# Per-sample Gram products with whole-chunk PSUM evacuation split between ScalarE and VectorE

A Trainium2 kernel in raw Bass, reviewed for correctness before it was run.

## The reference

~~~python
import numpy as np
import jax
import jax.numpy as jnp
def _softmax(x, axis=-1):
    return jax.nn.softmax(x, axis=axis)
def _gelu(x):
    return jax.nn.gelu(x, approximate=True)
def _silu(x):
    return jax.nn.silu(x)
def _sigmoid(x):
    return jax.nn.sigmoid(x)
def _layernorm(x, axis=-1, eps=1e-05):
    m = jnp.mean(x, axis=axis, keepdims=True)
    v = jnp.var(x, axis=axis, keepdims=True)
    return (x - m) / jnp.sqrt(v + eps)
def _scatter_add(tgt, idx, src, axis=0):
    return tgt.at[idx].add(src)
def _segment_sum(src, seg, n):
    return jax.ops.segment_sum(src, seg, n)
kernel_name = 'mk_dlrm_tower_d1_rec_r8_6635b7'
def setup_inputs(seed: int=0):
    np.random.seed(seed)
    _w = jnp.asarray
    def _rec_inputs():
        import jax
        import jax.numpy as jnp
        _tk = jax.random.key(seed)
        ids = jnp.stack([jax.random.randint(jax.random.fold_in(_tk, 200 + f), (2048,), 0, v, jnp.int32) for f, v in enumerate([125000, 1000, 12500, 12500, 12500, 1000, 12500, 1250, 1000, 12500, 1250, 1250, 1000, 1000, 1000, 1250, 12500, 12500, 12500, 1250, 1250, 1000, 1250, 1250, 1000, 1000])], axis=1)
        tbl_0 = 0.05 * jax.random.normal(jax.random.fold_in(_tk, 500 + 0), (125000, 128), jnp.float32)
        tbl_1 = 0.05 * jax.random.normal(jax.random.fold_in(_tk, 500 + 1), (1000, 128), jnp.float32)
        tbl_2 = 0.05 * jax.random.normal(jax.random.fold_in(_tk, 500 + 2), (12500, 128), jnp.float32)
        tbl_3 = 0.05 * jax.random.normal(jax.random.fold_in(_tk, 500 + 3), (12500, 128), jnp.float32)
        tbl_4 = 0.05 * jax.random.normal(jax.random.fold_in(_tk, 500 + 4), (12500, 128), jnp.float32)
        tbl_5 = 0.05 * jax.random.normal(jax.random.fold_in(_tk, 500 + 5), (1000, 128), jnp.float32)
        tbl_6 = 0.05 * jax.random.normal(jax.random.fold_in(_tk, 500 + 6), (12500, 128), jnp.float32)
        tbl_7 = 0.05 * jax.random.normal(jax.random.fold_in(_tk, 500 + 7), (1250, 128), jnp.float32)
        tbl_8 = 0.05 * jax.random.normal(jax.random.fold_in(_tk, 500 + 8), (1000, 128), jnp.float32)
        tbl_9 = 0.05 * jax.random.normal(jax.random.fold_in(_tk, 500 + 9), (12500, 128), jnp.float32)
        tbl_10 = 0.05 * jax.random.normal(jax.random.fold_in(_tk, 500 + 10), (1250, 128), jnp.float32)
        tbl_11 = 0.05 * jax.random.normal(jax.random.fold_in(_tk, 500 + 11), (1250, 128), jnp.float32)
        tbl_12 = 0.05 * jax.random.normal(jax.random.fold_in(_tk, 500 + 12), (1000, 128), jnp.float32)
        tbl_13 = 0.05 * jax.random.normal(jax.random.fold_in(_tk, 500 + 13), (1000, 128), jnp.float32)
        tbl_14 = 0.05 * jax.random.normal(jax.random.fold_in(_tk, 500 + 14), (1000, 128), jnp.float32)
        tbl_15 = 0.05 * jax.random.normal(jax.random.fold_in(_tk, 500 + 15), (1250, 128), jnp.float32)
        tbl_16 = 0.05 * jax.random.normal(jax.random.fold_in(_tk, 500 + 16), (12500, 128), jnp.float32)
        tbl_17 = 0.05 * jax.random.normal(jax.random.fold_in(_tk, 500 + 17), (12500, 128), jnp.float32)
        tbl_18 = 0.05 * jax.random.normal(jax.random.fold_in(_tk, 500 + 18), (12500, 128), jnp.float32)
        tbl_19 = 0.05 * jax.random.normal(jax.random.fold_in(_tk, 500 + 19), (1250, 128), jnp.float32)
        tbl_20 = 0.05 * jax.random.normal(jax.random.fold_in(_tk, 500 + 20), (1250, 128), jnp.float32)
        tbl_21 = 0.05 * jax.random.normal(jax.random.fold_in(_tk, 500 + 21), (1000, 128), jnp.float32)
        tbl_22 = 0.05 * jax.random.normal(jax.random.fold_in(_tk, 500 + 22), (1250, 128), jnp.float32)
        tbl_23 = 0.05 * jax.random.normal(jax.random.fold_in(_tk, 500 + 23), (1250, 128), jnp.float32)
        tbl_24 = 0.05 * jax.random.normal(jax.random.fold_in(_tk, 500 + 24), (1000, 128), jnp.float32)
        tbl_25 = 0.05 * jax.random.normal(jax.random.fold_in(_tk, 500 + 25), (1000, 128), jnp.float32)
        _rk = jax.random.fold_in(_tk, 7)
        r_dense_x = -0.000514642 + 1.00011 * jax.random.normal(jax.random.fold_in(_rk, 101), (2048, 128), jnp.float32)
        W_top1 = 0.0456912 * jax.random.normal(jax.random.fold_in(_tk, 801), (479, 512), jnp.float32)
        W_top2 = 0.0441942 * jax.random.normal(jax.random.fold_in(_tk, 802), (512, 256), jnp.float32)
        W_top3 = 0.0625 * jax.random.normal(jax.random.fold_in(_tk, 803), (256, 1), jnp.float32)
        b_top1 = jnp.zeros((512,), jnp.float32)
        b_top2 = jnp.zeros((256,), jnp.float32)
        return (r_dense_x, ids, tbl_0, tbl_1, tbl_2, tbl_3, tbl_4, tbl_5, tbl_6, tbl_7, tbl_8, tbl_9, tbl_10, tbl_11, tbl_12, tbl_13, tbl_14, tbl_15, tbl_16, tbl_17, tbl_18, tbl_19, tbl_20, tbl_21, tbl_22, tbl_23, tbl_24, tbl_25, W_top1, b_top1, W_top2, b_top2, W_top3)
    r_dense_x, ids, tbl_0, tbl_1, tbl_2, tbl_3, tbl_4, tbl_5, tbl_6, tbl_7, tbl_8, tbl_9, tbl_10, tbl_11, tbl_12, tbl_13, tbl_14, tbl_15, tbl_16, tbl_17, tbl_18, tbl_19, tbl_20, tbl_21, tbl_22, tbl_23, tbl_24, tbl_25, W_top1, b_top1, W_top2, b_top2, W_top3 = _rec_inputs()
    def _L0_rec_setup():
        import jax, jax.numpy as jnp
        import numpy as np
        F = 26
        D = 128
        B = 2048
        _TRIU_I, _TRIU_J = np.triu_indices(F + 1, k=1)
        _TRIU_I = jnp.asarray(_TRIU_I)
        _TRIU_J = jnp.asarray(_TRIU_J)
        key = jax.random.key(seed)
        k1, k2 = jax.random.split(key)
        sparse_x = jax.random.normal(k1, (B, F, D), dtype=jnp.float32)
        dense_x = jax.random.normal(k2, (B, D), dtype=jnp.float32)
        return {'sparse_x': sparse_x, 'dense_x': dense_x}
    _L0_rec_all = _L0_rec_setup()
    _L0_rec_in = {k: v for k, v in _L0_rec_all.items() if k in ()}
    del _L0_rec_all
    return {'r_dense_x': r_dense_x, 'ids': ids, 'tbl_0': tbl_0, 'tbl_1': tbl_1, 'tbl_2': tbl_2, 'tbl_3': tbl_3, 'tbl_4': tbl_4, 'tbl_5': tbl_5, 'tbl_6': tbl_6, 'tbl_7': tbl_7, 'tbl_8': tbl_8, 'tbl_9': tbl_9, 'tbl_10': tbl_10, 'tbl_11': tbl_11, 'tbl_12': tbl_12, 'tbl_13': tbl_13, 'tbl_14': tbl_14, 'tbl_15': tbl_15, 'tbl_16': tbl_16, 'tbl_17': tbl_17, 'tbl_18': tbl_18, 'tbl_19': tbl_19, 'tbl_20': tbl_20, 'tbl_21': tbl_21, 'tbl_22': tbl_22, 'tbl_23': tbl_23, 'tbl_24': tbl_24, 'tbl_25': tbl_25, 'W_top1': W_top1, 'b_top1': b_top1, 'W_top2': W_top2, 'b_top2': b_top2, 'W_top3': W_top3}
def reference(r_dense_x, ids, tbl_0, tbl_1, tbl_2, tbl_3, tbl_4, tbl_5, tbl_6, tbl_7, tbl_8, tbl_9, tbl_10, tbl_11, tbl_12, tbl_13, tbl_14, tbl_15, tbl_16, tbl_17, tbl_18, tbl_19, tbl_20, tbl_21, tbl_22, tbl_23, tbl_24, tbl_25, W_top1, b_top1, W_top2, b_top2, W_top3):
    import jax
    import jax.numpy as jnp
    def _L0_rec_ref(sparse_x, dense_x):
        import jax, jax.numpy as jnp
        import numpy as np
        F = 26
        D = 128
        B = 2048
        _TRIU_I, _TRIU_J = np.triu_indices(F + 1, k=1)
        _TRIU_I = jnp.asarray(_TRIU_I)
        _TRIU_J = jnp.asarray(_TRIU_J)
        combined = jnp.concatenate([sparse_x, dense_x[:, None, :]], axis=1)
        interact = jnp.einsum('bfd,bgd->bfg', combined, combined)
        return interact[:, _TRIU_I, _TRIU_J]
    e = jnp.stack([tbl_0[ids[:, 0]], tbl_1[ids[:, 1]], tbl_2[ids[:, 2]], tbl_3[ids[:, 3]], tbl_4[ids[:, 4]], tbl_5[ids[:, 5]], tbl_6[ids[:, 6]], tbl_7[ids[:, 7]], tbl_8[ids[:, 8]], tbl_9[ids[:, 9]], tbl_10[ids[:, 10]], tbl_11[ids[:, 11]], tbl_12[ids[:, 12]], tbl_13[ids[:, 13]], tbl_14[ids[:, 14]], tbl_15[ids[:, 15]], tbl_16[ids[:, 16]], tbl_17[ids[:, 17]], tbl_18[ids[:, 18]], tbl_19[ids[:, 19]], tbl_20[ids[:, 20]], tbl_21[ids[:, 21]], tbl_22[ids[:, 22]], tbl_23[ids[:, 23]], tbl_24[ids[:, 24]], tbl_25[ids[:, 25]]], axis=1)
    z = _L0_rec_ref(e, r_dense_x)
    z = z.reshape(z.shape[0], -1)
    h = jnp.concatenate([z, r_dense_x], axis=1)
    h = jnp.maximum(h @ W_top1 + b_top1, 0.0)
    h = jnp.maximum(h @ W_top2 + b_top2, 0.0)
    y = h @ W_top3
    return y
_drawn_inputs = setup_inputs
def setup_inputs(seed=0):
    import zlib
    import numpy as np
    out = dict(_drawn_inputs(seed))
    spreads = {'b_top1': (0.0, 0.1), 'b_top2': (0.0, 0.1)}
    factors = {}
    for name, (base, spread) in spreads.items():
        noise = np.random.default_rng([zlib.crc32(name.encode()), seed]).standard_normal(out[name].shape)
        drawn = base * np.exp(spread * noise) if base else spread * noise
        out[name] = jnp.asarray(drawn.astype(out[name].dtype))
    for name, factor in factors.items():
        out[name] = (out[name] * factor).astype(out[name].dtype)
    return out
~~~

## The kernel before

This version passed the check below.

~~~python
from contextlib import ExitStack
import numpy as np
import concourse.bass as bass
from concourse import mybir
P = 128
B = 2048
D = 128
NF = 27
DENSE = 26
QUAD = 32
SPG = P // QUAD
GROUPS = P // SPG
TILES = B // P
BT = 4
NB = TILES // BT
SB = BT * P
ONEHOT = [1, 5, 8, 12, 13, 14, 21, 24, 25]
GATHERED = [f for f in range(26) if f not in ONEHOT]
NG = len(GATHERED)
NO = len(ONEHOT)
OH_ROWS = 1000
OH_K = 8
OH_P = OH_ROWS // OH_K
OH_SPLIT = 112
TCH = 4
TF = (NG + TCH - 1) // TCH
GC = 4
CG = GROUPS // GC
GS = 2
IDB = 3
IR, IW = 3, 172
NS = 4
NX = 2
NA = NO - NX
ND = 1 + NO - NS
COLUMN_OF = GATHERED + ONEHOT[NA:] + ONEHOT[NO - NS:NA] + [DENSE] + ONEHOT[:NO - NS]
NPAIR = NF * (NF - 1) // 2
HALF = (NF - 1) // 2
TOP = NF - HALF
PITCH = NF + HALF
ZK = 3
ZP = NPAIR // ZK
H1, H2 = 512, 256
M1, M2 = H1 // P, H2 // P
F32 = mybir.dt.float32
F32R = mybir.dt.float32r
I32 = mybir.dt.int32
ALU = mybir.AluOpType
ACT = mybir.ActivationFunctionType
JOBS = [(b, 0, SB) for b in range(NB - 1)] + [(NB - 1, 0, 2 * P), (NB - 1, 2 * P, 3 * P)]
TAIL_JOB = (NB - 1, SB - P, SB)
def pair_order():
    return [(g, (g + k) % NF) for g in range(NF) for k in range(1, HALF + 1)]
def top1_row_order():
    first = {}
    for i in range(NF):
        for j in range(i + 1, NF):
            first[(i, j)] = len(first)
    rows = []
    for a, b in pair_order():
        i, j = sorted((COLUMN_OF[a], COLUMN_OF[b]))
        rows.append(first[(i, j)])
    return rows + list(range(NPAIR, NPAIR + D))
def tile_steps(t):
    b, u = divmod(t, BT)
    last = b == NB - 1
    T = [("T", t, c) for c in range(TF)]
    G = [("G", t, c) for c in range(GC)]
    Z = [("Z", t - 1)]
    PT, PN = [("P", t)], [("P", t + 1)]
    O = [("O", b + 1, m) for m in range(NO)]
    def L(job):
        return [("L", job, 1, m) for m in range(M1)] + [("L", job, 2, m) for m in range(M2)] + [("L", job, 3, 0)]
    J = L(b - 1) if b else []
    N, E = L(NB - 1), L(NB)
    if t == 0:
        A = [("O", 0, m) for m in range(NA)]
        S = [("S", m) for m in range(NA)]
        return (S[0:4] + A[0:1] + S[4:5] + A[1:2] + S[5:6] + T[0:1] + A[2:3] + S[6:7] + T[1:2] + A[3:4] + T[2:3]
                + A[4:5] + T[3:4] + A[5:6] + T[4:5] + A[6:7] + PT + O[0:1] + G)
    if t == TILES - 1:
        return (T[0:1] + N[4:6] + T[1:2] + Z + PT + E[0:4] + T[2:3] + N[6:7] + E[4:6] + T[3:4] + E[6:7] + T[4:5] + G)
    if last and u == 0:
        K = L(b - 2)
        return T[0:2] + K[5:6] + T[2:3] + Z + T[3:4] + K[6:7] + PT + T[4:5] + J[0:2] + G
    if last and u == 1:
        return T[0:2] + J[2:3] + T[2:3] + J[3:4] + T[3:4] + Z + PT + T[4:5] + J[4:5] + G
    if last:
        return T[0:2] + J[5:6] + T[2:3] + Z + T[3:4] + J[6:7] + PT + N[0:2] + T[4:5] + N[2:4] + G
    if b == 0 and u == 1:
        return T[0:2] + O[1:2] + Z + T[2:3] + PT + O[2:3] + T[3:5] + G
    if b == 0 and u == 2:
        return T[0:2] + O[3:4] + Z + T[2:3] + PT + O[4:5] + T[3:5] + G[0:1] + PN + G[1:2] + O[5:6] + G[2:4] + O[6:7]
    if b == 0:
        return T[0:2] + O[7:8] + Z + T[2:3] + O[8:9] + T[3:5] + G
    if u == 0:
        return T[0:2] + O[0:1] + T[2:3] + Z + PT + J[0:1] + T[3:4] + O[1:2] + T[4:5] + J[1:2] + G
    if u == 1:
        return T[0:2] + J[2:3] + T[2:3] + PT + O[2:3] + T[3:4] + J[3:4] + T[4:5] + O[3:4] + Z + G
    if u == 2:
        return (T[0:2] + O[4:5] + Z + T[2:3] + PT + J[4:5] + T[3:5] + G[0:1] + PN + G[1:2] + O[5:6] + G[2:4] + O[6:7])
    if b + 2 == NB:
        return T[0:2] + O[7:8] + Z + T[2:4] + O[8:9] + T[4:5] + G
    return T[0:2] + J[5:6] + T[2:3] + Z + T[3:4] + O[7:8] + T[4:5] + J[6:7] + O[8:9] + G
def beside(step):
    return step[0] == "L" and step[1] >= NB - 2 and (step[3] % 2 == 1 or step[2] == 3)
END = [("Z", TILES - 1)]
TAIL = [("L", 1, m) for m in range(M1)] + [("L", 2, m) for m in range(M2)] + [("L", 3, 0)]
def bank_uses():
    steps = [s for t in range(TILES) for s in tile_steps(t) if s[0] in "ZL"] + END
    return [s for s in steps if not beside(s)], [s for s in steps if beside(s)]
BACK_INDEX, PROD_INDEX = [{s: i for i, s in enumerate(uses)} for uses in bank_uses()]
def onehots_of(t):
    return [s for s in tile_steps(t) if s[0] == "O" and s[1] > 0] if t < TILES else []
def ahead_of(t):
    return {0: OH_K, 1: OH_K, 2: 4, 3: 4}[t % BT] if t >= BT else OH_K
def copies_alone(t):
    return t < BT
def turned_copies(n):
    return max(n - GC * BT, 0)
def order_of(b, m):
    return NO * b + m - NX * (b > 0)
NP = NO * NB - NX
def build(nc, dense_t, ids, ids_t, w1, b1, w2, b2, w3, out, tables):
    with ExitStack() as ctx:
        def sb(name, shape, dt=F32):
            return ctx.enter_context(nc.sbuf_tensor(name, shape, dt))
        def psum(name, shape):
            return ctx.enter_context(nc.psum_tensor(name, shape, F32))
        def sem(name):
            return ctx.enter_context(nc.semaphore(name))
        ct = sb("ct", [P, 2, GROUPS, SPG, QUAD])
        gat = sb("gat", [P, GS, NG, D])
        idx = sb("idx", [P, TILES, NG + NX], I32)
        idb = sb("idb", [P, IDB, IR, IW + 1], I32)
        tab_hi = sb("tab_hi", [P, NO, OH_K, D], F32R)
        tab_lo = sb("tab_lo", [P, NO, OH_K, D], F32R)
        ring = sb("ring", [P, OH_K, IR * IW], F32R)
        oh = sb("oh", [P, 2, ND, SB])
        oh_last = sb("oh_last", [P, NS, SB])
        rowid_i = sb("rowid_i", [P, OH_K], I32)
        rowid = sb("rowid", [P, OH_K])
        ident = sb("ident", [P, P])
        z1_flat = sb("z1", [P, GROUPS * NF])
        z1 = z1_flat[:, :].rearrange("p (g f) -> p g f", f=NF)
        zc = z1_flat[:, 0:NPAIR]
        z2 = sb("z2", [P, NF, PITCH])
        zt = sb("zt", [P, ZK, SB])
        w1z = sb("w1z", [P, ZK, H1])
        w1d = sb("w1d", [P, H1])
        w2s = sb("w2s", [P, M1, H2])
        w3s = sb("w3s", [P, M2])
        b1s = sb("b1s", [P, M1])
        b2s = sb("b2s", [P, M2])
        h1 = sb("h1", [P, M1, SB])
        h2 = sb("h2", [P, M2, SB])
        front = psum("front", [P, 2, TCH, P])
        prod = psum("prod", [P, SB])
        gram = psum("gram", [P, 4, SB])
        back = psum("back", [P, SB])
        tail_banks = [front[:, i, :, :].rearrange("p f s -> p (f s)") for i in range(2)]
        tail_banks += [gram[:, i, :] for i in range(4)]
        tail_banks += [front[:, 0, 1:TCH, :].rearrange("p f s -> p (f s)")]
        ids_in = sem("ids_in")
        id_rows_in = sem("id_rows_in")
        rows_ready = sem("rows_ready")
        spread = sem("spread")
        spread_copied = sem("spread_copied")
        ids_rest_in = sem("ids_rest_in")
        dense_in = [sem(f"dense_in{i}") for i in range(2)]
        gathered = [[sem(f"gathered{i}_{c}") for c in range(TF)] for i in range(GS)]
        idb_in = [sem(f"idb_in{i}") for i in range(IDB)]
        table_in = [sem(f"table_in{m}") for m in range(NO)]
        weights_in = sem("weights_in")
        rowid_made = sem("rowid_made")
        ident_zeroed = sem("ident_zeroed")
        ident_ready = sem("ident_ready")
        rowid_ready = sem("rowid_ready")
        pads_ready = sem("pads_ready")
        hi_ready = sem("hi_ready")
        halves_copied = sem("halves_copied")
        lo_ready = sem("lo_ready")
        transposed = sem("transposed")
        front_free = sem("front_free")
        built = sem("built")
        used = sem("used")
        prod_free = sem("prod_free")
        placed = sem("placed")
        gram_done = sem("gram_done")
        gram_act = sem("gram_act")
        gram_dve = sem("gram_dve")
        z1_turned = sem("z1_turned")
        z2_wrapped = sem("z2_wrapped")
        pairs_ready = sem("pairs_ready")
        back_done = sem("back_done")
        back_free = sem("back_free")
        beside_done = sem("beside_done")
        tail_done = sem("tail_done")
        tail_free = sem("tail_free")
        y_ready = sem("y_ready")
        y_out = sem("y_out")
        def fill_columns(t, c):
            part = (c + TF - 1) % TF if t < BT else c
            return range(part * TCH, min((part + 1) * TCH, NG))
        def extra(t, c):
            return NX if t < BT and c == 0 else 0
        def extra_rows(t, e):
            return oh_last[:, e, t * D:(t + 1) * D]
        def gathers_landed(t, c):
            return sum(len(fill_columns(i, c)) + extra(i, c) for i in range(t % GS, t + 1, GS))
        def raw_table(m):
            if m < 2:
                return gat[0:OH_P, GS - 1, m * OH_K:(m + 1) * OH_K, :].rearrange("p i d -> p (i d)")
            if m < 5:
                return oh[0:OH_P, 1, 2 * (m - 2):2 * (m - 1), :].rearrange("p e s -> p (e s)")
            if m < 6:
                return oh_last[0:OH_P, NX:NX + 2, :].rearrange("p e s -> p (e s)")
            if m < 7:
                return zt[0:OH_P, 0:2, :].rearrange("p k s -> p (k s)")
            return h1[0:OH_P, 2 * (m - 7):2 * (m - 6), :].rearrange("p m s -> p (m s)")
        id_rows = idb[0:NA, 0, :, :].rearrange("p r c -> p (r c)")[:, 0:SB]
        id_rows_f = tab_lo[0:NA, NO - 1, 0:BT, :].rearrange("p k s -> p (k s)")
        pick_row = tab_hi[0:NA, NO - 1, 0:NA, :]
        ids_homes = [h2[:, 0, :], h2[:, 1, :], zt[:, 2, :]]
        def spread_ids(m):
            return gram[:, m % 2, :]
        def table_half(h):
            return gram[0:OH_P, 2 + h, :]
        def gram_bank(n):
            return gram[:, n % 4, 0:CG * 2 * NF].rearrange("p (i f) -> p i f", f=2 * NF)
        def products_home(b, m):
            return oh[:, b % 2, 1 + m, :] if m < NO - NS else oh_last[:, (m + NX - (NO - NS)) % NS, :]
        yrow = h2[0:1, 0, :]
        block = ctx.enter_context(nc.Block())
        @block.sync
        def _(sp):
            def load_idb(n):
                b, m = divmod(n + NX, NO)
                if n >= NA + IDB:
                    sp.wait_ge(built, OH_K * (n - IDB + 1))
                src = ids_t[m:m + 1, b * IR * IW:(b + 1) * IR * IW].rearrange("a (r c) -> a r c", r=IR)
                sp.dma_start(idb[:, n % IDB, :, 0:IW], src.to_broadcast([P, IR, IW])).then_inc(idb_in[n % IDB], 16)
            def load_dense(b):
                sp.dma_start(oh[:, b % 2, 0, :], dense_t[:, b * SB:(b + 1) * SB]).then_inc(dense_in[b % 2], 16)
            def store(job, columns):
                b, lo, hi = columns
                sp.wait_ge(y_ready, job + 1)
                sp.dma_start(out[b * SB + lo:b * SB + hi, :].rearrange("s a -> a s"), yrow[0:1, lo:hi]
                             ).then_inc(y_out, 16)
            sp.dma_start(idx[:, 0, :], ids[:, 0:NG + NX]).then_inc(ids_in, 16)
            sp.dma_start(id_rows, ids_t[0:NA, 0:SB]).then_inc(id_rows_in, 16)
            for m in range(NO):
                src = tables[ONEHOT[m]].rearrange("(p k) d -> p (k d)", k=OH_K)
                for lo, hi in ((0, OH_SPLIT), (OH_SPLIT, OH_P)):
                    sp.dma_start(raw_table(m)[lo:hi, :], src[lo:hi, :]).then_inc(table_in[m], 16)
                if m == 1:
                    sp.dma_start(idx[:, 1:TILES, :], ids[:, NG + NX:].rearrange("p (t f) -> p t f", f=NG + NX)
                                 ).then_inc(ids_rest_in, 16)
            sp.wait_ge(rows_ready, 2)
            for n in range(NA, NA + IDB):
                load_idb(n)
            load_dense(0)
            sp.dma_start(w1z[0:ZP, :, :], w1[0:NPAIR, :].rearrange("(k p) n -> p k n", p=ZP)).then_inc(weights_in, 16)
            sp.dma_start(w1d[:, :], w1[NPAIR:NPAIR + D, :]).then_inc(weights_in, 16)
            sp.dma_start(w2s[:, :, :], w2.rearrange("(k p) n -> p k n", p=P)).then_inc(weights_in, 16)
            with nc.allow_non_contiguous_dma(reason="small vectors, one element per partition"):
                sp.dma_start(w3s[:, :], w3.rearrange("(k p) n -> p (k n)", p=P)).then_inc(weights_in, 16)
                sp.dma_start(b1s[:, :], b1.rearrange("(k p) -> p k", p=P)).then_inc(weights_in, 16)
                sp.dma_start(b2s[:, :], b2.rearrange("(k p) -> p k", p=P)).then_inc(weights_in, 16)
            sp.wait_ge(lo_ready, 5)
            load_dense(1)
            for b in range(NB):
                for m in range(NO):
                    if order_of(b + 1, m) + IDB < NP:
                        load_idb(order_of(b + 1, m) + IDB)
                    if m == 2 and 2 <= b + 1 < NB:
                        sp.wait_ge(back_done, BACK_INDEX[("L", b - 1, 1, M1 - 1)] + 1)
                        sp.wait_ge(placed, BT * b)
                        load_dense(b + 1)
                if b > 0:
                    store(b - 1, JOBS[b - 1])
            for job in range(NB - 1, len(JOBS)):
                store(job, JOBS[job])
            store(len(JOBS), TAIL_JOB)
            sp.wait_ge(y_out, 16 * (len(JOBS) + 1))
        @block.gpsimd
        def _(pool):
            def gather(t):
                if t == GS - 1:
                    pool.wait_ge(lo_ready, 2)
                    pool.nop(nofuse=True)
                if t >= GS:
                    pool.wait_ge(transposed, TF * (t - GS + 1))
                    pool.nop(nofuse=True)
                for c in range(TF):
                    for i in fill_columns(t, c):
                        nc.gpsimd.indirect_dma_start(
                            out=gat[:, t % GS, i, :], out_offset=None, in_=tables[GATHERED[i]][:, :],
                            in_offset=bass.IndirectOffsetOnAxis(ap=idx[:, t, i:i + 1], axis=0),
                        ).then_inc(gathered[t % GS][c], 16)
                    for e, f in enumerate(ONEHOT[NA:NA + extra(t, c)]):
                        nc.gpsimd.indirect_dma_start(
                            out=extra_rows(t, e), out_offset=None, in_=tables[f][:, :],
                            in_offset=bass.IndirectOffsetOnAxis(ap=idx[:, t, NG + e:NG + e + 1], axis=0),
                        ).then_inc(gathered[t % GS][c], 16)
            nc.gpsimd.iota(rowid_i[:, :], pattern=[[1, OH_K]], base=0, channel_multiplier=OH_K).then_inc(rowid_made, 1)
            nc.gpsimd.memset(ident[:, :], 0.0).then_inc(ident_zeroed, 1)
            pool.wait_ge(ident_zeroed, 1)
            nc.gpsimd.affine_select(out=ident[:, :], in_=ident[:, :], compare_op=ALU.not_equal, fill=1.0, base=0,
                                    pattern=[[-1, P]], channel_multiplier=1).then_inc(ident_ready, 1)
            nc.gpsimd.memset(ct[:, :, :, :, NF:QUAD], 0.0).then_inc(pads_ready, 1)
            pool.wait_ge(ids_in, 16)
            pool.nop(nofuse=True)
            gather(0)
            pool.wait_ge(ids_rest_in, 16)
            pool.nop(nofuse=True)
            for t in range(1, TILES):
                gather(t)
        @block.tensor
        def _(pe):
            def transpose_fill(t, c):
                cols = fill_columns(t, c)
                pe.wait_ge(gathered[t % GS][c], 16 * gathers_landed(t, c))
                if TF * t + c >= 2:
                    pe.wait_ge(front_free, TF * t + c - 1)
                for n, col in enumerate(cols):
                    ins = nc.tensor.transpose(front[:, (TF * t + c) % 2, n, :], gat[:, t % GS, col, :], ident[:, :])
                for e in range(extra(t, c)):
                    ins = nc.tensor.transpose(front[:, (TF * t + c) % 2, len(cols) + e, :], extra_rows(t, e), ident[:, :])
                ins.then_inc(transposed, 1)
            def onehot_products(b, m):
                n = order_of(b, m)
                if n == 0:
                    pe.wait_ge(hi_ready, 1)
                    for k in range(OH_K):
                        pe.wait_ge(built, k + 1)
                        nc.tensor.matmul(prod[:, :], tab_hi[0:OH_P, m, k, :], ring[0:OH_P, k, 0:SB],
                                         start=(k == 0), stop=False)
                    pe.wait_ge(lo_ready, 1)
                    for k in range(OH_K):
                        nc.tensor.matmul(prod[:, :], tab_lo[0:OH_P, m, k, :], ring[0:OH_P, k, 0:SB],
                                         start=False, stop=(k == OH_K - 1)).then_inc(used, 1)
                    return
                if b == 0 or (b == 1 and m >= NA):
                    pe.wait_ge(hi_ready, m + 1)
                    pe.wait_ge(lo_ready, m + 1)
                if n > 0:
                    pe.wait_ge(prod_free, n)
                for k in range(OH_K):
                    pe.wait_ge(built, OH_K * n + k + 1)
                    nc.tensor.matmul(prod[:, :], tab_hi[0:OH_P, m, k, :], ring[0:OH_P, k, 0:SB],
                                     start=(k == 0), stop=False)
                    nc.tensor.matmul(prod[:, :], tab_lo[0:OH_P, m, k, :], ring[0:OH_P, k, 0:SB],
                                     start=False, stop=(k == OH_K - 1)).then_inc(used, 1)
            def spread_field(m):
                if m == 0:
                    pe.wait_ge(rows_ready, 2)
                if m >= 2:
                    pe.wait_ge(spread_copied, m - 1)
                nc.tensor.matmul(spread_ids(m), pick_row[:, m, :], id_rows_f, start=True, stop=True).then_inc(spread, 1)
            def gram_chunk(t, c):
                n = GC * t + c
                if n < 4:
                    pe.wait_ge(spread_copied, NA)
                    pe.wait_ge(lo_ready, NO)
                if c == 0:
                    pe.wait_ge(front_free, TF * (t + 1))
                    pe.wait_ge(placed, t + 1)
                    if t == 0:
                        pe.wait_ge(pads_ready, 1)
                if n >= 4:
                    pe.wait_ge(gram_act, n - 3)
                    if turned_copies(n - 3):
                        pe.wait_ge(gram_dve, turned_copies(n - 3))
                for i in range(CG):
                    for h in range(2):
                        two = ct[:, t % 2, c * CG + i, 2 * h:2 * h + 2, :]
                        ins = nc.tensor.matmul(gram_bank(n)[64 * h:64 * (h + 1), i, :].rearrange("p (j f) -> p j f", j=2),
                                               two.rearrange("p j f -> p (j f)"), two[:, :, 0:NF], start=True, stop=True)
                ins.then_inc(gram_done, 1)
            def bank_clear(step):
                if step in PROD_INDEX:
                    pe.wait_ge(prod_free, NP + PROD_INDEX[step])
                elif BACK_INDEX[step] > 0:
                    pe.wait_ge(back_free, BACK_INDEX[step])
            def inputs_ready(job, n):
                if n == 1:
                    b, _, hi = JOBS[job]
                    pe.wait_ge(back_free, BACK_INDEX[("Z", BT * b + hi // P - 1)] + 1)
                    return
                for m in range((M1, M2)[n - 2]):
                    step = ("L", job, n - 1, m)
                    if step in PROD_INDEX:
                        pe.wait_ge(prod_free, NP + PROD_INDEX[step] + 1)
                    else:
                        pe.wait_ge(back_free, BACK_INDEX[step] + 1)
            def turn_pairs(t):
                pe.wait_ge(pairs_ready, t + 1)
                bank_clear(("Z", t))
                for k in range(ZK):
                    ins = nc.tensor.transpose(back[0:ZP, k * P:(k + 1) * P], zc[:, k * ZP:(k + 1) * ZP], ident[:, :])
                ins.then_inc(back_done, 1)
            def dense_part(bank, columns, m):
                b, lo, hi = columns
                nc.tensor.matmul(bank[:, 0:hi - lo], w1d[:, m * P:(m + 1) * P], oh[:, b % 2, 0, lo:hi], start=True, stop=False)
            def layer_block(bank, columns, n, m):
                b, lo, hi = columns
                units = slice(m * P, (m + 1) * P)
                dst = bank[:, 0:hi - lo]
                if n == 1:
                    if columns != TAIL_JOB:
                        dense_part(bank, columns, m)
                    for k in range(ZK):
                        ins = nc.tensor.matmul(dst, w1z[0:ZP, k, units], zt[0:ZP, k, lo:hi],
                                               start=False, stop=(k == ZK - 1))
                elif n == 2:
                    for k in range(M1):
                        ins = nc.tensor.matmul(dst, w2s[:, k, units], h1[:, k, lo:hi], start=(k == 0), stop=(k == M1 - 1))
                else:
                    for k in range(M2):
                        for j in range((hi - lo) // P):
                            ins = nc.tensor.matmul(bank[QUAD * j:QUAD * j + 1, 0:P], w3s[:, k:k + 1],
                                                   h2[:, k, lo + j * P:lo + (j + 1) * P],
                                                   start=(k == 0), stop=(k == M2 - 1))
                return ins
            def layer_step(job, n, m):
                if (job, n, m) == (0, 1, 0):
                    pe.wait_ge(weights_in, 16 * 6)
                bank_clear(("L", job, n, m))
                if m == 0:
                    inputs_ready(job, n)
                if beside(("L", job, n, m)):
                    layer_block(prod, JOBS[job], n, m).then_inc(beside_done, 1)
                else:
                    layer_block(back, JOBS[job], n, m).then_inc(back_done, 1)
            pe.wait_ge(ident_ready, 1)
            for t in range(TILES):
                for kind, *q in tile_steps(t):
                    if kind == "T":
                        transpose_fill(*q)
                    elif kind == "S":
                        spread_field(*q)
                    elif kind == "O":
                        onehot_products(*q)
                    elif kind == "G":
                        gram_chunk(*q)
                    elif kind == "Z":
                        turn_pairs(*q)
                    elif kind == "L":
                        layer_step(*q)
            for m in range(M1):
                if m == 2:
                    pe.wait_ge(gram_act, GC * (TILES - 1) + 2)
                    pe.wait_ge(gram_dve, turned_copies(GC * (TILES - 1) + 2))
                dense_part(tail_banks[m], TAIL_JOB, m)
            turn_pairs(TILES - 1)
            pe.wait_ge(back_free, BACK_INDEX[("Z", TILES - 1)] + 1)
            for i, (_, n, m) in enumerate(TAIL):
                if n > 1:
                    pe.wait_ge(tail_free, M1 if n == 2 else M1 + M2)
                layer_block(tail_banks[i], TAIL_JOB, n, m).then_inc(tail_done, 1)
        @block.scalar
        def _(act):
            def split_high(m):
                act.wait_ge(table_in[m], 32)
                nc.scalar.copy(tab_hi[0:OH_P, m, :, :].rearrange("p k d -> p (k d)"), raw_table(m)).then_inc(hi_ready, 1)
            def copy_halves(m):
                act.wait_ge(table_in[m], 32)
                if m > 0:
                    act.wait_ge(lo_ready, m)
                for h in range(2):
                    nc.scalar.copy(table_half(h), raw_table(m)[:, h * SB:(h + 1) * SB]).then_inc(halves_copied, 1)
            def copy_products(b, m):
                n = order_of(b, m)
                act.wait_ge(used, OH_K * (n + 1))
                if (b, m) == (1, 0):
                    act.wait_ge(lo_ready, 5)
                if b > 0 and m == NO - NS:
                    act.wait_ge(placed, BT * b)
                nc.scalar.copy(products_home(b, m), prod[:, :]).then_inc(prod_free, 1)
            def place_columns(t):
                b, u = divmod(t, BT)
                if u == 0:
                    act.wait_ge(prod_free, order_of(b + 1, 0))
                    act.wait_ge(dense_in[b % 2], 16 * (b // 2 + 1))
                if t >= 2:
                    act.wait_ge(gram_done, GC * (t - 1))
                src = oh[:, b % 2, :, u * P:(u + 1) * P].rearrange("p e (j g) -> p e j g", j=SPG)
                nc.scalar.copy(ct[:, t % 2, :, :, NG + NS:NF].rearrange("p g j e -> p e j g"), src)
                first = NX if b == 0 else 0
                src = oh_last[:, first:NS, u * P:(u + 1) * P].rearrange("p e (j g) -> p e j g", j=SPG)
                nc.scalar.copy(ct[:, t % 2, :, :, NG + first:NG + NS].rearrange("p g j e -> p e j g"), src
                               ).then_inc(placed, 1)
            def copy_fill(t, c):
                act.wait_ge(transposed, TF * t + c + 1)
                cols = fill_columns(t, c)
                n = len(cols) + extra(t, c)
                src = front[:, (TF * t + c) % 2, 0:n, :].rearrange("p f (j g) -> p f j g", j=SPG)
                nc.scalar.copy(ct[:, t % 2, :, :, cols.start:cols.start + n].rearrange("p g j f -> p f j g"), src
                               ).then_inc(front_free, 1)
            def copy_gram(t, c):
                act.wait_ge(gram_done, GC * t + c + 1)
                if c == 0 and t > 0:
                    act.wait_ge(z1_turned, t)
                for j in range(SPG) if copies_alone(t) else (0, 1):
                    ins = nc.scalar.copy(z1[QUAD * j:QUAD * (j + 1), c * CG:(c + 1) * CG, :],
                                         gram_bank(GC * t + c)[QUAD * j:QUAD * (j + 1), :, NF * (j % 2):NF * (j % 2 + 1)])
                ins.then_inc(gram_act, 1)
            def copy_pairs(t):
                u = t % BT
                if t == 0:
                    act.wait_ge(lo_ready, NA)
                act.wait_ge(back_done, BACK_INDEX[("Z", t)] + 1)
                nc.scalar.copy(zt[0:ZP, :, u * P:(u + 1) * P], back[0:ZP, 0:ZK * P].rearrange("p (k s) -> p k s", k=ZK)
                               ).then_inc(back_free, 1)
            def finish_block(bank, columns, job, n, m, free):
                _, lo, hi = columns
                if n < 3:
                    h, bias = ((h1, b1s), (h2, b2s))[n - 1]
                    if (n, m) == (2, 0) and 0 < job < NB:
                        act.wait_ge(y_out, 16 * job)
                    nc.scalar.activation(h[:, m, lo:hi], bank[:, 0:hi - lo], ACT.Relu, bias=bias[:, m:m + 1]
                                         ).then_inc(free, 1)
                else:
                    for j in range((hi - lo) // P):
                        ins = nc.scalar.copy(yrow[0:1, lo + j * P:lo + (j + 1) * P], bank[QUAD * j:QUAD * j + 1, 0:P])
                    ins.then_inc(y_ready, 1)
                    if free is not tail_free:
                        act.wait_ge(y_ready, job + 1)
                        act.nop(nofuse=True).then_inc(free, 1)
            def finish_step(job, n, m):
                if (job, n, m) == (0, 1, 0):
                    act.wait_ge(weights_in, 16 * 6)
                if beside(("L", job, n, m)):
                    act.wait_ge(beside_done, PROD_INDEX[("L", job, n, m)] + 1)
                    finish_block(prod, JOBS[job], job, n, m, prod_free)
                else:
                    act.wait_ge(back_done, BACK_INDEX[("L", job, n, m)] + 1)
                    finish_block(back, JOBS[job], job, n, m, back_free)
            def copy_spread(m):
                act.wait_ge(spread, m + 1)
                if m >= 3:
                    act.wait_ge(built, OH_K * (m - 2))
                nc.scalar.copy(ids_homes[m % 3], spread_ids(m)).then_inc(spread_copied, 1)
            for m in range(3):
                copy_spread(m)
            split_high(0)
            copy_halves(0)
            split_high(1)
            for t in range(TILES):
                for kind, *q in tile_steps(t):
                    if kind == "T":
                        copy_fill(*q)
                    elif kind == "O":
                        if q[0] == 0:
                            copy_halves(q[1] + 1)
                            if q[1] + 2 < NO:
                                split_high(q[1] + 2)
                        copy_products(*q)
                        if q[0] == 0 and q[1] + 3 < NA:
                            copy_spread(q[1] + 3)
                        if tuple(q) == (0, NA - 1):
                            for m in range(NA + 1, NO):
                                copy_halves(m)
                    elif kind == "P":
                        place_columns(*q)
                    elif kind == "G":
                        copy_gram(*q)
                    elif kind == "Z":
                        copy_pairs(*q)
                    elif kind == "L":
                        finish_step(*q)
            copy_pairs(TILES - 1)
            for i, (_, n, m) in enumerate(TAIL):
                act.wait_ge(tail_done, i + 1)
                finish_block(tail_banks[i], TAIL_JOB, len(JOBS), n, m, tail_free)
        @block.vector
        def _(dve):
            def split_low(m):
                dve.wait_ge(hi_ready, m + 1)
                for h in range(2):
                    dve.wait_ge(halves_copied, 2 * m + h + 1)
                    rows = slice(h * OH_K // 2, (h + 1) * OH_K // 2)
                    ins = nc.vector.tensor_sub(tab_lo[0:OH_P, m, rows, :].rearrange("p k d -> p (k d)"), table_half(h),
                                               tab_hi[0:OH_P, m, rows, :].rearrange("p k d -> p (k d)"))
                ins.then_inc(lo_ready, 1)
            def build_chunk(b, m, k):
                n = order_of(b, m)
                if b == 0:
                    if k == 0:
                        dve.wait_ge(spread_copied, m + 1)
                    if n > 0:
                        dve.wait_ge(used, OH_K * (n - 1) + k + 1)
                    nc.vector.tensor_scalar(ring[0:OH_P, k, 0:SB], ids_homes[m % 3][0:OH_P, :], rowid[0:OH_P, k:k + 1], None,
                                            ALU.is_equal).then_inc(built, 1)
                    return
                if k == 0:
                    dve.wait_ge(idb_in[n % IDB], 16 * ((n - NA) // IDB + 1))
                dve.wait_ge(used, OH_K * (n - 1) + k + 1)
                nc.vector.tensor_scalar(ring[0:OH_P, k, :], idb[0:OH_P, n % IDB, :, 0:IW], rowid[0:OH_P, k:k + 1], None,
                                        ALU.is_equal).then_inc(built, 1)
            def copy_gram(t, c):
                dve.wait_ge(gram_done, GC * t + c + 1)
                if c == 0 and t > 0:
                    dve.wait_ge(z1_turned, t)
                for j in (2, 3):
                    ins = nc.vector.tensor_copy(z1[QUAD * j:QUAD * (j + 1), c * CG:(c + 1) * CG, :],
                                                gram_bank(GC * t + c)[QUAD * j:QUAD * (j + 1), :, NF * (j % 2):NF * (j % 2 + 1)])
                ins.then_inc(gram_dve, 1)
            def pick_pairs(t):
                dve.wait_ge(gram_act, GC * (t + 1))
                if turned_copies(GC * (t + 1)):
                    dve.wait_ge(gram_dve, turned_copies(GC * (t + 1)))
                if t > 0:
                    dve.wait_ge(pairs_ready, t)
                nc.vector.transpose(z2[:, :, 0:QUAD], z1[:, :, :].rearrange("p g f -> p f g")).then_inc(z1_turned, 1)
                dve.wait_ge(z1_turned, t + 1)
                nc.vector.tensor_copy(z2[:, TOP:NF, NF:PITCH], z2[:, TOP:NF, 0:HALF]).then_inc(z2_wrapped, 1)
                if t > 0:
                    dve.wait_ge(back_done, BACK_INDEX[("Z", t - 1)] + 1)
                nc.vector.tensor_copy(zc[:, 0:TOP * HALF].rearrange("p (g k) -> p g k", k=HALF), windows(z2, 0, TOP))
                dve.wait_ge(z2_wrapped, t + 1)
                nc.vector.tensor_copy(zc[:, TOP * HALF:NPAIR].rearrange("p (g k) -> p g k", k=HALF),
                                      windows(z2, TOP, HALF)).then_inc(pairs_ready, 1)
            dve.wait_ge(rowid_made, 1)
            nc.vector.tensor_copy(rowid[:, :], rowid_i[:, :]).then_inc(rowid_ready, 1)
            dve.wait_ge(rowid_ready, 1)
            dve.wait_ge(ident_ready, 1)
            nc.vector.tensor_copy(pick_row, ident[0:NA, 0:NA].unsqueeze(2).to_broadcast([NA, NA, P])).then_inc(rows_ready, 1)
            dve.wait_ge(id_rows_in, 16)
            nc.vector.tensor_copy(id_rows_f, id_rows).then_inc(rows_ready, 1)
            def build(field, lo, hi):
                _, b, m = field
                for k in range(lo, hi):
                    build_chunk(b, m, k)
            def build_some(fields, lo, hi):
                for field in fields:
                    build(field, lo, hi)
            build(("O", 0, 0), 0, OH_K)
            split_low(0)
            for m in range(1, NA):
                split_low(m)
                build(("O", 0, m), 0, OH_K)
            for m in range(NA, NO):
                split_low(m)
            made = 0
            for t in range(TILES):
                fields = onehots_of(t)
                late_pick = t > BT and t % BT == 0 and fields
                if t > 0 and not late_pick:
                    pick_pairs(t - 1)
                if fields:
                    build(fields[0], made, OH_K)
                if late_pick:
                    pick_pairs(t - 1)
                after = fields[-1:] if t % BT == 2 else []
                for field in fields[1:len(fields) - len(after)]:
                    build(field, 0, OH_K)
                first = after or onehots_of(t + 1)[0:1]
                made = ahead_of(t) if first else 0
                if t % BT != 2 or copies_alone(t):
                    build_some(first, 0, made)
                if not copies_alone(t):
                    for c in range(GC):
                        copy_gram(t, c)
                        if t % BT == 2 and c == 1:
                            build_some(first, 0, made)
                if after:
                    build(after[0], made, OH_K)
                    first = onehots_of(t + 1)[0:1]
                    made = 0
            pick_pairs(TILES - 1)
def windows(z2, row, n):
    flat = z2[:, :, :].rearrange("p g f -> p (g f)")
    start = row * PITCH + row + 1
    rows = flat[:, start:start + (n - 1) * (PITCH + 1) + HALF]
    return bass.AP(tensor=rows.tensor, offset=rows.offset, ap=[list(rows.ap[0]), [PITCH + 1, n], [1, HALF]])
def kernel(**inputs):
    import concourse.bacc as bacc
    from concourse.bass_utils import run_bass_kernel_spmd as run
    nc = bacc.Bacc("TRN2", target_bir_lowering=False, num_devices=1, dynamic_dma_scratch_size=8192)
    laid = {
        "dense_t": np.asarray(inputs["r_dense_x"]).T,
        "ids": np.asarray(inputs["ids"])[:, GATHERED + ONEHOT[NA:]].reshape(TILES, P, NG + NX).transpose(1, 0, 2).reshape(P, -1),
        "ids_t": np.pad(np.asarray(inputs["ids"]).T[ONEHOT].reshape(NO, NB, SB), ((0, 0), (0, 0), (0, IR * IW - SB))
                        ).reshape(NO, NB * IR * IW),
        "w1": np.asarray(inputs["W_top1"])[top1_row_order()],
        "b1": inputs["b_top1"],
        "w2": inputs["W_top2"],
        "b2": inputs["b_top2"],
        "w3": inputs["W_top3"],
    }
    for f in range(26):
        laid[f"tbl_{f}"] = inputs[f"tbl_{f}"]
    arrays, aps = {}, {}
    for name, a in laid.items():
        a = np.ascontiguousarray(a)
        arrays["in_" + name] = a
        aps[name] = nc.dram_tensor("in_" + name, a.shape, mybir.dt.from_np(a.dtype), kind="ExternalInput").ap()
    out = nc.dram_tensor("out_y", (B, 1), F32, kind="ExternalOutput").ap()
    tables = [aps.pop(f"tbl_{f}") for f in range(26)]
    build(nc, out=out, tables=tables, **aps)
    r = run(nc, [arrays], core_ids=[0])
    return r.results[0]["out_y"]
~~~

## The change

The pairwise dot products were computed two samples per matmul, with the useful diagonal blocks then cut out of PSUM quadrant by quadrant. This version issues one 27 by 27 product per sample, placed in its own 32-partition quadrant, so each chunk's bank already has the layout of `z1`. Each chunk then leaves PSUM in one 128-partition copy. ScalarE copies every chunk of the first four tiles and the even chunks afterwards, VectorE copies the odd ones, and `copies_of` gives the matching semaphore counts.

~~~diff
--- before.py
+++ after.py
@@ -113,12 +113,13 @@
 def onehots_of(t):
     return [s for s in tile_steps(t) if s[0] == "O" and s[1] > 0] if t < TILES else []
 def ahead_of(t):
     return {0: OH_K, 1: OH_K, 2: 4, 3: 4}[t % BT] if t >= BT else OH_K
-def copies_alone(t):
-    return t < BT
-def turned_copies(n):
-    return max(n - GC * BT, 0)
+def scalar_copies(t, c):
+    return t < BT or c % 2 == 0
+def copies_of(n):
+    by_scalar = sum(scalar_copies(i // GC, i % GC) for i in range(n))
+    return by_scalar, n - by_scalar
 def order_of(b, m):
     return NO * b + m - NX * (b > 0)
 NP = NO * NB - NX
 def build(nc, dense_t, ids, ids_t, w1, b1, w2, b2, w3, out, tables):
@@ -226,9 +227,9 @@
             return gram[:, m % 2, :]
         def table_half(h):
             return gram[0:OH_P, 2 + h, :]
         def gram_bank(n):
-            return gram[:, n % 4, 0:CG * 2 * NF].rearrange("p (i f) -> p i f", f=2 * NF)
+            return gram[:, n % 4, 0:CG * NF].rearrange("p (i f) -> p i f", f=NF)
         def products_home(b, m):
             return oh[:, b % 2, 1 + m, :] if m < NO - NS else oh_last[:, (m + NX - (NO - NS)) % NS, :]
         yrow = h2[0:1, 0, :]
         block = ctx.enter_context(nc.Block())
@@ -368,16 +369,17 @@
                     pe.wait_ge(placed, t + 1)
                     if t == 0:
                         pe.wait_ge(pads_ready, 1)
                 if n >= 4:
-                    pe.wait_ge(gram_act, n - 3)
-                    if turned_copies(n - 3):
-                        pe.wait_ge(gram_dve, turned_copies(n - 3))
+                    by_scalar, by_vector = copies_of(n - 3)
+                    if scalar_copies(t - 1, c):
+                        pe.wait_ge(gram_act, by_scalar)
+                    else:
+                        pe.wait_ge(gram_dve, by_vector)
                 for i in range(CG):
-                    for h in range(2):
-                        two = ct[:, t % 2, c * CG + i, 2 * h:2 * h + 2, :]
-                        ins = nc.tensor.matmul(gram_bank(n)[64 * h:64 * (h + 1), i, :].rearrange("p (j f) -> p j f", j=2),
-                                               two.rearrange("p j f -> p (j f)"), two[:, :, 0:NF], start=True, stop=True)
+                    for j in range(SPG):
+                        one = ct[:, t % 2, c * CG + i, j, 0:NF]
+                        ins = nc.tensor.matmul(gram_bank(n)[QUAD * j:QUAD * j + NF, i, :], one, one, start=True, stop=True)
                 ins.then_inc(gram_done, 1)
             def bank_clear(step):
                 if step in PROD_INDEX:
                     pe.wait_ge(prod_free, NP + PROD_INDEX[step])
@@ -449,10 +451,11 @@
                     elif kind == "L":
                         layer_step(*q)
             for m in range(M1):
                 if m == 2:
-                    pe.wait_ge(gram_act, GC * (TILES - 1) + 2)
-                    pe.wait_ge(gram_dve, turned_copies(GC * (TILES - 1) + 2))
+                    by_scalar, by_vector = copies_of(GC * (TILES - 1) + 2)
+                    pe.wait_ge(gram_act, by_scalar)
+                    pe.wait_ge(gram_dve, by_vector)
                 dense_part(tail_banks[m], TAIL_JOB, m)
             turn_pairs(TILES - 1)
             pe.wait_ge(back_free, BACK_INDEX[("Z", TILES - 1)] + 1)
             for i, (_, n, m) in enumerate(TAIL):
@@ -501,12 +504,9 @@
             def copy_gram(t, c):
                 act.wait_ge(gram_done, GC * t + c + 1)
                 if c == 0 and t > 0:
                     act.wait_ge(z1_turned, t)
-                for j in range(SPG) if copies_alone(t) else (0, 1):
-                    ins = nc.scalar.copy(z1[QUAD * j:QUAD * (j + 1), c * CG:(c + 1) * CG, :],
-                                         gram_bank(GC * t + c)[QUAD * j:QUAD * (j + 1), :, NF * (j % 2):NF * (j % 2 + 1)])
-                ins.then_inc(gram_act, 1)
+                nc.scalar.copy(z1[:, c * CG:(c + 1) * CG, :], gram_bank(GC * t + c)).then_inc(gram_act, 1)
             def copy_pairs(t):
                 u = t % BT
                 if t == 0:
                     act.wait_ge(lo_ready, NA)
@@ -563,9 +563,9 @@
                             for m in range(NA + 1, NO):
                                 copy_halves(m)
                     elif kind == "P":
                         place_columns(*q)
-                    elif kind == "G":
+                    elif kind == "G" and scalar_copies(*q):
                         copy_gram(*q)
                     elif kind == "Z":
                         copy_pairs(*q)
                     elif kind == "L":
@@ -600,18 +600,16 @@
                 nc.vector.tensor_scalar(ring[0:OH_P, k, :], idb[0:OH_P, n % IDB, :, 0:IW], rowid[0:OH_P, k:k + 1], None,
                                         ALU.is_equal).then_inc(built, 1)
             def copy_gram(t, c):
                 dve.wait_ge(gram_done, GC * t + c + 1)
-                if c == 0 and t > 0:
+                if c == 1:
                     dve.wait_ge(z1_turned, t)
-                for j in (2, 3):
-                    ins = nc.vector.tensor_copy(z1[QUAD * j:QUAD * (j + 1), c * CG:(c + 1) * CG, :],
-                                                gram_bank(GC * t + c)[QUAD * j:QUAD * (j + 1), :, NF * (j % 2):NF * (j % 2 + 1)])
-                ins.then_inc(gram_dve, 1)
+                nc.vector.tensor_copy(z1[:, c * CG:(c + 1) * CG, :], gram_bank(GC * t + c)).then_inc(gram_dve, 1)
             def pick_pairs(t):
-                dve.wait_ge(gram_act, GC * (t + 1))
-                if turned_copies(GC * (t + 1)):
-                    dve.wait_ge(gram_dve, turned_copies(GC * (t + 1)))
+                by_scalar, by_vector = copies_of(GC * (t + 1))
+                dve.wait_ge(gram_act, by_scalar)
+                if by_vector:
+                    dve.wait_ge(gram_dve, by_vector)
                 if t > 0:
                     dve.wait_ge(pairs_ready, t)
                 nc.vector.transpose(z2[:, :, 0:QUAD], z1[:, :, :].rearrange("p g f -> p f g")).then_inc(z1_turned, 1)
                 dve.wait_ge(z1_turned, t + 1)
@@ -657,15 +655,15 @@
                 for field in fields[1:len(fields) - len(after)]:
                     build(field, 0, OH_K)
                 first = after or onehots_of(t + 1)[0:1]
                 made = ahead_of(t) if first else 0
-                if t % BT != 2 or copies_alone(t):
+                if t % BT != 2 or t < BT:
                     build_some(first, 0, made)
-                if not copies_alone(t):
-                    for c in range(GC):
+                for c in range(GC):
+                    if not scalar_copies(t, c):
                         copy_gram(t, c)
-                        if t % BT == 2 and c == 1:
-                            build_some(first, 0, made)
+                    if t % BT == 2 and t >= BT and c == 1:
+                        build_some(first, 0, made)
                 if after:
                     build(after[0], made, OH_K)
                     first = onehots_of(t + 1)[0:1]
                     made = 0
~~~

## The check

The check is the build for the chip, then a run in the instruction-level simulator with its race detector on. The run must end, and the outputs must be finite and agree with the reference within bounds. The ways it can end:

A. it passes
B. a data race: two accesses to the same memory (SBUF, PSUM or DRAM) that nothing orders, a PSUM bank conflict among them
C. a semaphore race: a wait that different increments can meet, or an increment or clear that is not ordered with a wait and can change what the wait sees
D. deadlock or hang: instructions wait on each other for ever, whether the build finds the cycle, the simulator stops, or the run times out
E. NaN or inf turns up in an output or on the way
F. wrong values: finite, but they differ from the reference by more than the check allows
G. a read of memory that was never written or still holds another tile's data, or an access out of bounds
H. the build refuses the kernel: no space, an operand or instruction that the hardware rules do not allow, or a check of the builder such as low-precision accumulation
I. the chip stops the program with an error

## The review, before the run

**Least trusted: rows of the Gram banks that no matmul writes.** The new product is `gram_bank(n)[QUAD * j:QUAD * j + NF, i, :]`, so it writes 27 rows of each 32-row quadrant. Rows 27–31, 59–63, 91–95 and 123–127 are left alone. The evacuation `nc.scalar.copy(z1[:, c * CG:(c + 1) * CG, :], gram_bank(GC * t + c))` reads all 128 partitions. Before, `two` was 64 columns wide and included the pads zeroed by `memset(ct[..., NF:QUAD], 0.0)`, so all 64 output rows were written.

What those rows hold depends on earlier users of each bank.
- Banks 0 and 1 were filled by `spread_ids(m)`, a matmul with 128 stationary columns over 512 columns. Every row is finite.
- Banks 2 and 3 were filled only by `table_half(h)`, which is `gram[0:OH_P, 2 + h, :]` with `OH_P` = 125. Rows 123 and 124 hold table data. Rows 125, 126 and 127 were never written.

Nothing else touches banks 2 and 3 before the tail. A matmul leaves the data on a quadrant's inactive partitions untouched (the Trainium skill, "PSUM — Partial Sum Buffer"). So `copy_gram(0, 2)` on ScalarE reads 3 × 216 unwritten fp32 values, which the simulator holds as NaN, and writes them into `z1[125:128, 16:24, :]`. Chunk 3 does the same.

**Does the NaN reach the result?** The block transpose gives `z2[32j+g, f, p] = z1[32j+p, g, f]`, so the NaNs land in columns 29–31. For rows 0–13 `windows` reads columns g+1 to g+13, at most 26. For rows 14–26 the wrap copy overwrites columns 27–39 first. The final values do not depend on them. Failure therefore depends on non-finite data being stopped at an instruction, which would be at this first copy or at the transpose.

**Bank reuse, safe.** Chunk n reuses the bank of chunk n−4. At n=21 that is chunk 17, `copies_of(18)` = (17, 1), and PE waits `gram_dve` ≥ 1. At n=22, `copies_of(19)` = (18, 1), and chunk 18 is the eighteenth ScalarE copy. At t=4 `scalar_copies(t - 1, c)` is true, so PE uses `gram_act`.

**Tail, safe.** `copies_of(62)` covers chunks 60 and 61, the last users of banks 0 and 1. Banks 2 and 3 are taken after `turn_pairs(15)`, whose `pairs_ready` wait follows every copy.

**`z1` and its alias `zc`, safe.** ScalarE waits `z1_turned` at c=0 and VectorE at c=1. Later chunks follow in program order. Both also wait on `gram_done` for tile t, and PE issues `Z(t-1)` before `G(t)`, so `zc` has been read.

**`ct` reuse, safe.** ScalarE no longer waits on chunk 3 of tile t−2. It does wait on `gram_done` for `(t-1, 0)` before `copy_fill(t, …)`, which covers it. `place_columns` keeps its explicit wait.

**Deadlock, none found.** At u=2 VectorE copies chunk 1, builds four chunks of O6, then copies chunk 3. PE runs G1, O5, G2, G3, and O5 was built earlier. PE's waits are now weaker than before.

**Semaphore counts, safe.** `gram_act` and `gram_dve` each have one incrementing engine, and `pick_pairs` waits for both totals.

**Shapes and rules, safe.** Output starts are 0/32/64/96. 8 × 27 = 216 columns fit in one bank. Both sides of each copy are [128, 8, 27]. Nothing accumulates, since each product has `start=True, stop=True`.

**Numerics, safe.** The 128-term fp32 dot products are unchanged.

Chances: A 23%, B 4%, C 2%, D 3%, E 40%, F 2%, G 23%, H 2%, I 1%.

Forecast: E

## The result

The version read memory that it had not written, or went out of bounds.

~~~text
RuntimeError: Attempt to read data for psum tensor gram (id: 3) accessed memory that's partially uninitialized
~~~

## The repair

A later version passed the same check. Against the failing version:

~~~diff
--- before.py
+++ after.py
@@ -377,8 +377,9 @@
                         pe.wait_ge(gram_dve, by_vector)
                 for i in range(CG):
                     for j in range(SPG):
-                        one = ct[:, t % 2, c * CG + i, j, 0:NF]
-                        ins = nc.tensor.matmul(gram_bank(n)[QUAD * j:QUAD * j + NF, i, :], one, one, start=True, stop=True)
+                        one = ct[:, t % 2, c * CG + i, j, :]
+                        ins = nc.tensor.matmul(gram_bank(n)[QUAD * j:QUAD * (j + 1), i, :], one, one[:, 0:NF],
+                                               start=True, stop=True)
                 ins.then_inc(gram_done, 1)
             def bank_clear(step):
                 if step in PROD_INDEX:
~~~

## Why

The failing version stopped writing rows that its new copies still read.

The matmul writes `gram_bank(n)[QUAD * j:QUAD * j + NF, i, :]`. That is 27 rows of each 32-row quadrant: 0–26, 32–58, 64–90 and 96–122. The evacuation `nc.scalar.copy(z1[:, c * CG:(c + 1) * CG, :], gram_bank(GC * t + c))` reads all 128 partitions over 8 × 27 = 216 columns.

The earlier version also read whole quadrants, with `QUAD * j:QUAD * (j + 1)`. There the stationary operand was `two.rearrange("p j f -> p (j f)")`, 64 columns with the pads included, so the 64-row output slice was fully written. The change narrowed the writer and left the reader at full height.

Whether an unwritten row counts as uninitialised depends on the bank's earlier users.

- **Banks 0 and 1** served `spread_ids(m)`. Its stationary operand `pick_row[:, m, :]` has 128 columns and the bank has 512, so every row had been written. The skipped rows hold old data.
- **Banks 2 and 3** served only `table_half(h)`, which is `gram[0:OH_P, 2 + h, :]` with `OH_P` = 1000 / 8 = 125. In quadrant 3 the matmul then writes rows 96–122. Rows 123–124 hold old table data, and rows 125–127 have never been written.

By this history the first bad read is chunk 2 of tile 0, `copy_gram(0, 2)` on ScalarE. The first four tiles are copied by ScalarE alone. Of its 128 × 216 values, 3 × 216 = 648 were never written, which fits "partially uninitialized" for the tensor `gram`.

The repair changes the matmul in three linked places:

- `one = ct[:, t % 2, c * CG + i, j, :]` makes the stationary operand 32 columns wide.
- The output becomes `gram_bank(n)[QUAD * j:QUAD * (j + 1), i, :]`, so all 32 rows are written.
- `one[:, 0:NF]` keeps the moving operand at 27 columns, so the bank layout stays 216 wide.

Columns 27–31 of `ct` come from `memset(ct[:, :, :, :, NF:QUAD], 0.0)`. The wait on `pads_ready` was already there. No later copy overwrites those columns, because `place_columns` and `copy_fill` stay below `NF`. The added rows are therefore zeros.

This is a cure of the read, not a mask: every element that the copy reads now has a writer in the same chunk. It does not alter the values that reach the output. The transpose carries the extra rows to columns 27–31 of `z2`, where the pair windows either do not look or find the wrapped copy `z2[:, TOP:NF, NF:PITCH]`.

Moving `start=True, stop=True)` to its own line changes nothing. The even/odd split of the copies, `copies_of` and all the waits are the same in the failing and the repaired version, so they have no part in the fault.

The message names neither bank, chunk nor instruction. The chunk is therefore reasoned from the code. A checker that counted data as unwritten once a `start=True` product had cleared its bits would also have refused the two passing versions. There too each quadrant of a bank takes eight such products, each of which clears the bits of the whole bank on that quadrant (the Trainium skill, "PSUM — Partial Sum Buffer"), and the copies read the columns of all eight.

## On a chip

On a chip this would most likely do no harm: the unwritten rows would return whatever PSUM held, and the code drops them as columns 27–31 of `z2` before any pair is picked. This rests on the code's indexing and on the Trainium skill's PSUM page, which says that a matmul leaves the data on a quadrant's inactive partitions untouched. It was not run on a chip.

## The review in hindsight

The review found the cause and chose another letter. It named the 27-row product, the 128-row copy, `OH_P` = 125 and rows 125–127 of banks 2 and 3, and it traced where those values go. All of that agrees with the message.

The step that went wrong is "Failure therefore depends on non-finite data being stopped at an instruction". It named the first copy as one place where the run could stop, but took the objection to be to the NaN values. The tool objected to the read itself.

The review's own words, "Rows 125, 126 and 127 were never written", describe case G directly. The read of unwritten bytes comes before any NaN value can be used, so the earliest event in its trace should have set the letter.

## What to carry to other kernels

When a change narrows what a matmul writes, compare the new output rows with the rows of every copy that evacuates the bank. List the earlier users of each bank with their partition counts: a bank that has been filled only over 125 partitions still has three rows with no writer. A read of those rows can fail the check even when the values are discarded later. Multiplying with zeroed pad columns so that the product fills the whole quadrant gives every row that is read a writer.
